# A change to a kernel

A Trainium2 kernel in raw Bass. Each change is traced through the code before it is run; then its result is given, and at the end why.

## The inputs

From the reference program:

~~~python
kernel_name = 'mk_adaln_d1_jaxref_r8_e7e124'
~~~

The reference program's inputs, by name, type and shape:

~~~text
L0_attn_hidden_states: float32 [8, 256, 128]
L0_attn_ln1_g: float32 [128]
L0_attn_ln1_b: float32 [128]
L0_attn_wq: float32 [128, 128]
L0_attn_bq: float32 [128]
L0_attn_wk: float32 [128, 128]
L0_attn_bk: float32 [128]
L0_attn_wv: float32 [128, 128]
L0_attn_bv: float32 [128]
L0_attn_wproj: float32 [128, 128]
L0_attn_bproj: float32 [128]
L0_attn_ln2_g: float32 [128]
L0_attn_ln2_b: float32 [128]
L0_attn_w1: float32 [128, 512]
L0_attn_b1: float32 [512]
L0_attn_w2: float32 [512, 128]
L0_attn_b2: float32 [128]
L0_ffn_Wg: float32 [8, 128, 128]
L0_ffn_Wu: float32 [8, 128, 128]
L0_ffn_Wd: float32 [8, 128, 128]
L0_ffn_Wr: float32 [128, 8]
L0_ffn_temperature: float32 [1]
L0_c: float32 [8, 128]
L0_wmod: float32 [128, 768]
~~~

## The kernel

This version passes the check below. Parts that the changes do not touch are left out, as marked.

~~~python
from contextlib import ExitStack
import concourse.bass as bass
from concourse import mybir
from concourse.alu_op_type import AluOpType as ALU
F32 = mybir.dt.float32
BF16 = mybir.dt.bfloat16
ACT = mybir.ActivationFunctionType
AX_X = mybir.AxisListType.X
P = 128
B, S, D = 8, 256, 128
TPB = S // P
NT = B * TPB
NH, HD = 16, 8
H2 = NH // 2
WIN = 64
PAD = WIN // 4
LINE = S + 2 * PAD
TERMS = 6
ROWS = HD * TERMS
VC = 2 * HD
FF = 4
E = 8
GT = 4
NG = NT // GT
GW = GT * P
EPS = 1e-5
SCALE = float(HD) ** -0.5
CA, SA, GA, GB = range(4)
LN1G, LN1B, BQ, BK, BV, LN2G, LN2B, B1 = range(8)
ZONE_MID = 0.36787944117144233
ZONE_LOW = 0.21231792754821915
ZONE_HIGH = 0.5
def build(nc, x, wqkvp, w1, w2, wg, wu, wd, wr, temp, c_t, wmod, cols, rows, ident, alpha, vmask,
          mones, selw, earlier, out):
    ctx = ExitStack()
    def sb(name, shape, dt=F32):
        return ctx.enter_context(nc.sbuf_tensor(name, shape, dt))
    def sem(name):
        return ctx.enter_context(nc.semaphore(name))
    ahead_by = {}
    def counts_from(s, n):
        ahead_by[s.name] = n
        return s
    def after(s, n):
        return (max(n, 0) if isinstance(n, int) else n) + ahead_by.get(s.name, 0)
    def apart(eng):
        eng.sem_inc(waits_met, 1)
    def ds(i, n):
        return slice(i, i + n) if isinstance(i, int) else bass.ds(i, n)
    with ctx:
# ... lines 51 to 125 left out
        bk = [ctx.enter_context(nc.psum_tensor(f"bank{i}", [P, 512], F32)) for i in range(8)]
        psa, psb, (psv, pst), (w0b, w1b) = bk[0:2], bk[2:4], bk[4:6], bk[6:8]
        scr = nc.dram_tensor("stack_scratch", [B, P, TERMS, 2, LINE], BF16, kind="Internal").ap()
# ... lines 129 to 153 left out
        b_done, exp_done = sem("b_done"), sem("exp_done")
        pv_done = sem("pv_done")
        pvs_ready, pt_done = sem("pvs_ready"), sem("pt_done")
        norm_step = sem("norm_step")
        ctx_done, ctxt_ready = sem("ctx_done"), sem("ctxt_ready")
        proj_done, att_ready = sem("proj_done"), sem("att_ready")
        ln2_step, ln2_root = sem("ln2_step"), sem("ln2_root")
        gate_step = sem("gate_step")
        xh2_ready = sem("xh2_ready")
        t2_done, h2t_ready = sem("t2_done"), sem("h2t_ready")
        w1_done, gelu_done = sem("w1_done"), sem("gelu_done")
        w2_done = sem("w2_done")
        resb_ready = sem("resb_ready")
        comb_step = sem("comb_step")
        ln3_step, ln3_root = sem("ln3_step"), sem("ln3_root")
        t3_done, h3t_ready = sem("t3_done"), sem("h3t_ready")
        router_done = sem("router_done")
        rt_step, rt_exp = sem("rt_step"), sem("rt_exp")
        wt_done, wt_ready = sem("wt_done"), sem("wt_ready")
        gate_done, up_done, wb_done = sem("gate_done"), sem("up_done"), sem("wb_done")
        silu_done, sw_done, hh_ready = sem("silu_done"), sem("sw_done"), sem("hh_ready")
        down_done = sem("down_done")
        fin_step = sem("fin_step")
        out_stored = sem("out_stored")
        ahead = [att_ready, ctxt_ready, proj_done, ctx_done, norm_step, exp_done, pv_done, pvs_ready, pt_done, ln2_step, h2t_ready, t2_done,
                 gelu_done, comb_step, w2_done, t3_done, silu_done, hh_ready, fin_step, sw_done, down_done]
        for s in ahead:
            counts_from(s, 1)
        counts_from(out_stored, 16)
        block = ctx.enter_context(nc.Block())
        def steps(eng, step):
            with eng.Fori(0, (B - 2) // 2) as i:
                for n in range(2):
                    step(2 * i + n, n, True, True)
            step(B - 2, 0, False, True)
            step(B - 1, 1, False, False)
        @block.sync
        def _(sp):
            def write_parts(b):
                sp.wait_ge(parts_step, after(parts_step, 3 * (b + 1)))
                apart(sp)
                dst = scr[ds(b, 1)].rearrange("b p t k n -> (b p) t k n")
                for t0, n, k, src in ((0, 3, 0, parts[:, 0:1, 0, :].broadcast_to([P, 3, LINE])),
                                      (3, 2, 0, parts[:, 1:2, 0, :].broadcast_to([P, 2, LINE])),
                                      (5, 1, 0, parts[:, 2:3, 0, :]),
                                      (0, 3, 1, parts[:, :, 1, :]),
                                      (3, 2, 1, parts[:, 0:2, 1, :]),
                                      (5, 1, 1, parts[:, 0:1, 1, :])):
                    sp.dma_start(dst[:, t0:t0 + n, k, :], src).then_inc(scr_written, 16)
            def read_stacks(b, n):
                sp.wait_ge(scr_written, after(scr_written, 96 * (b + 1)))
                apart(sp)
                sp.wait_ge(b_done, after(b_done, 8 * (b - 1)))
                apart(sp)
                for k, stack in enumerate((qst[n], kst[n])):
                    for r in range(2):
                        src = scr_rows[ds(b, 1), r, k].rearrange("b r h n -> (b r) h n")
                        sp.dma_start(stack[64 * r:64 * r + ROWS], src).then_inc(stack_ready, 16)
            def write_mrow(b, n, hf):
                sp.wait_ge(mt_ready, after(mt_ready, 2 * b + hf + 1))
                apart(sp)
                for part in range(2):
                    for half in range(2):
                        r = 2 * part + half
                        sp.dma_start(mrow[n][r:r + 1, 32 * hf:32 * hf + 32, :],
                                     mt[32 * part:32 * part + 32, WIN * half:WIN * half + WIN]
                                     ).then_inc(mrow_ready, 16)
            x_v = x.rearrange("b (k p) d -> p (b k) d", p=P)
            sp.dma_start(xs[:, 0:2], x_v[:, 0:2]).then_inc(x_first, 16)
            sp.dma_start(cts[:], c_t).then_inc(c_loaded, 16)
            sp.dma_start(wms[:], wmod.rearrange("p (c d) -> p c d", c=6)).then_inc(c_loaded, 16)
            for dst, src in ((col, cols), (row, rows.rearrange("o (r d) -> o r d", r=2).broadcast_to([P, 2, D])),
                             (idf, ident)):
                sp.dma_start(dst[:], src).then_inc(small_loaded, 16)
            sp.dma_start(xs[:, 2:NT], x_v[:, 2:NT]).then_inc(x_rest, 16)
            sp.dma_start(wa[:], wqkvp.rearrange("p (c d) -> p c d", c=4)).then_inc(wa_loaded, 16)
            for dst, src in ((alph, alpha), (vmsk, vmask), (monesf, mones)):
                sp.dma_start(dst[:], src).then_inc(small_loaded, 16)
            write_parts(0)
            read_stacks(0, 0)
            write_parts(1)
            write_mrow(0, 0, 0)
            write_mrow(0, 0, 1)
            read_stacks(1, 1)
            for dst, src in ((w1s, w1.rearrange("p (c d) -> p c d", c=FF)),
                             (w2s, w2.rearrange("(c p) d -> p c d", p=P)),
                             (wgs, wg.rearrange("e p i -> p e i")), (wus, wu.rearrange("e p i -> p e i")),
                             (wds, wd.rearrange("e p i -> p e i")), (wrs, wr),
                             (temps, temp.rearrange("(o n) -> o n", o=1).broadcast_to([P, 1])),
                             (selwf, selw), (earl, earlier.rearrange("o e f -> o e f").broadcast_to([P, E, E]))):
                sp.dma_start(dst[:], src).then_inc(late_loaded, 16)
            def step(b, n, prep, ahead):
                if ahead:
                    write_mrow(b + 1, 1 - n, 0)
                if prep:
                    write_parts(b + 2)
                    read_stacks(b + 2, n)
                if ahead:
                    write_mrow(b + 1, 1 - n, 1)
            steps(sp, step)
            out_v = out.rearrange("b (k p) d -> p (b k) d", p=P)
            with sp.Fori(0, NG // 2) as i:
                for n in range(2):
                    g = 2 * i + n
                    sp.wait_ge(fin_step, after(fin_step, 2 * g + 2))
                    apart(sp)
                    sp.dma_start(out_v[:, ds(GT * g, GT)], fin[n][:]).then_inc(out_stored, 16)
            sp.wait_ge(out_stored, after(out_stored, 16 * NG))
        @block.tensor
        def _(pe):
            def modulation(b, bank):
                pe.wait_ge(scb_ready, after(scb_ready, 1 if b < 2 else 2))
                if b >= 6:
                    pe.wait_ge(mod_ready, after(mod_ready, 2 * (b - 5)))
                pe.matmul(bank[:], scb[:, b, :], wms[:, 0:4, :], start=True, stop=True).then_inc(mod_done, 1)
            def transpose_x(b):
                pe.wait_ge(ln_dve, after(ln_dve, 14 * (b + 1)))
                for k in range(TPB):
                    m = pe.transpose(w0b[:, k * P:(k + 1) * P], x1h[:, k, :], idf[:])
                m.then_inc(xt_done, 1)
            def project_qk(b, n):
                pe.wait_ge(x1t_ready, after(x1t_ready, 2 * (b + 1)))
                pe.matmul(w0b[:, 0:LINE], wa[:, 0, :], x1t[n][:], start=True, stop=True)
                pe.matmul(w1b[:, 0:LINE], wa[:, 1, :], x1t[n][:], start=True, stop=True
                          ).then_inc(qk_done, 1)
            def project_v(b, n):
                pe.wait_ge(x1v_ready, after(x1v_ready, b + 1))
                for eo in range(2):
                    for sel in range(2):
                        j, at = 2 * eo + sel, 32 * eo + P * sel
                        m = pe.matmul(w0b[:, j * P:(j + 1) * P], x1v[n][:, at:at + P], wa[:, 2, :],
                                      start=True, stop=True)
                m.then_inc(v_done, 1)
            def spans(g):
                eo, par, sel = g // 4, g // 2 % 2, g % 2
                return par, [(half, 32 * (4 * sel + 2 * half + eo)) for half in range(2)]
            def scores_a(b, n, g):
                pe.wait_ge(stack_ready, after(stack_ready, 64 * (b + 1)))
                if g == 0:
                    pe.wait_ge(mt_ready, after(mt_ready, 2 * b))
                elif g == 1:
                    pe.wait_ge(att_ready, after(att_ready, b - 1))
                else:
                    pe.wait_ge(max_done, after(max_done, 8 * b + g - 1))
                apart(pe)
                par, halves = spans(g)
                rows_ = slice(64 * par, 64 * par + ROWS)
                for h2 in range(H2):
                    for half, at in halves:
                        m = pe.matmul(psa[g % 2][WIN * half:WIN * half + WIN, WIN * h2:WIN * h2 + WIN],
                                      qst[n][rows_, h2, at:at + WIN], kst[n][rows_, h2, at:at + WIN],
                                      start=True, stop=True)
                m.then_inc(a_done, 1)
            def scores_b(b, n, g):
                pe.wait_ge(mrow_ready, after(mrow_ready, 128 * b + 64 * (g // 4 + 1)))
                if g:
                    pe.wait_ge(exp_done, after(exp_done, 8 * b + g - 1))
                par, halves = spans(g)
                bank = psb[g % 2]
                pe.matmul(bank[:], monesb[:], mrow[n][:, H2 * g:H2 * g + H2, :], start=True, stop=False,
                          skip_group_check=True)
                rows_ = slice(64 * par, 64 * par + ROWS)
                for h2 in range(H2):
                    for half, at in halves:
                        m = pe.matmul(bank[WIN * half:WIN * half + WIN, WIN * h2:WIN * h2 + WIN],
                                      kst[n][rows_, h2, at:at + WIN], qst[n][rows_, h2, at:at + WIN],
                                      start=False, stop=True, skip_group_check=True)
                m.then_inc(b_done, 1)
            def transpose_m(b, hf, bank):
                pe.wait_ge(mp_step, after(mp_step, 4 * b + 2 * hf + 2))
                apart(pe)
                pe.transpose(bank[0:64, 0:64].bitcast(BF16), mp[:].rearrange("p a c -> p (a c)"), idb[:]
                             ).then_inc(mt_done, 1)
            def probs_v(b, n, gp):
                pe.wait_ge(exp_done, after(exp_done, 8 * b + 2 * gp + 2))
                pe.wait_ge(v_ready, after(v_ready, 4 * (b + 1)))
                pe.wait_ge(pvs_ready, after(pvs_ready, 4 * b + gp))
                eo, par = gp // 2, gp % 2
                for h2 in range(H2):
                    m = pe.matmul(psv[WIN * (h2 % 2):WIN * (h2 % 2) + WIN, P * (h2 // 2):P * (h2 // 2) + P],
                                  vb[n][:, eo, H2 * par + h2, :, :, :], prob[gp % 2][:, h2, :, :],
                                  start=True, stop=True)
                m.then_inc(pv_done, 1)
            def turn_sums(b, gp):
                pe.wait_ge(pvs_ready, after(pvs_ready, 4 * b + gp + 1))
                pe.wait_ge(norm_step, after(norm_step, 4 * (4 * b + gp)))
                for k in range(H2 // 2):
                    m = pe.transpose(pst[:, k * P:(k + 1) * P], pvs[:, k, :], idf[:])
                m.then_inc(pt_done, 1)
            def gather_context(b):
                pe.wait_ge(norm_step, after(norm_step, 16 * (b + 1)))
                for eo in range(2):
                    for half in range(2):
                        at = 32 * eo + WIN * half
                        dst = w1b[:, at:at + 2 * P].rearrange("p (s q) -> p s q", s=2)[:, :, 0:WIN]
                        m = pe.matmul(dst, ctxn[:, eo, half, :], idf[:], start=(eo == half == 0), stop=True,
                                      skip_group_check=True)
                m.then_inc(ctx_done, 1)
            def project_out(b, b_next):
                pe.wait_ge(ctxt_ready, after(ctxt_ready, b + 1))
                pe.wait_ge(max_done, after(max_done, 8 * b + 16) if b_next else after(max_done, 8 * B))
                for k in range(TPB):
                    m = pe.matmul(psa[1][:, k * P:(k + 1) * P], ctxt[:, k * P:(k + 1) * P], wa[:, 3, :],
                                  start=True, stop=True)
                m.then_inc(proj_done, 1)
            for s in ahead:
                pe.sem_inc(s, 1)
            pe.sem_inc(out_stored, 16)
            pe.wait_ge(c_loaded, after(c_loaded, 32))
            modulation(0, bk[0])
            modulation(1, bk[1])
            pe.wait_ge(sc_step, after(sc_step, 3))
            for j in range(2):
                m = pe.matmul(w0b[:, B * j:B * j + B], wms[:, 4 + j, :], sce[:, 3, :], start=True, stop=True)
            m.then_inc(modt_done, 1)
            for b in range(2, 6):
                modulation(b, bk[b])
            pe.wait_ge(small_loaded, after(small_loaded, 96))
            pe.wait_ge(wa_loaded, after(wa_loaded, 16))
            pe.wait_ge(consts, after(consts, 3))
            pe.wait_ge(modt_ready, after(modt_ready, 2))
            transpose_x(0)
            modulation(6, bk[0])
            project_qk(0, 0)
            modulation(7, bk[1])
            pe.wait_ge(qk_ready, after(qk_ready, 4))
            project_v(0, 0)
            pe.wait_ge(v_ready, after(v_ready, 4))
            transpose_x(1)
            project_qk(1, 1)
            pe.wait_ge(mod_ready, after(mod_ready, 2 * B))
            for g in range(5):
                scores_a(0, 0, g)
            pe.wait_ge(qk_ready, after(qk_ready, 8))
            transpose_m(0, 0, w1b)
            for g in range(5, 8):
                scores_a(0, 0, g)
            project_v(1, 1)
            transpose_m(0, 1, psa[0])
            scores_b(0, 0, 0)
            scores_b(0, 0, 1)
            def step(b, n, prep, ahead):
                def a(g):
                    if ahead:
                        scores_a(b + 1, 1 - n, g)
                scores_b(b, n, 2)
                probs_v(b, n, 0)
                a(0)
                scores_b(b, n, 3)
                turn_sums(b, 0)
                a(1)
                scores_b(b, n, 4)
                a(2)
                if prep:
                    pe.wait_ge(v_ready, after(v_ready, 4 * (b + 2)))
                    transpose_x(b + 2)
                probs_v(b, n, 1)
                a(3)
                if prep:
                    pe.wait_ge(ctxt_ready, after(ctxt_ready, b))
                    project_qk(b + 2, n)
                scores_b(b, n, 5)
                turn_sums(b, 1)
                a(4)
                if ahead:
                    if prep:
                        pe.wait_ge(qk_ready, after(qk_ready, 4 * (b + 3)))
                    else:
                        pe.wait_ge(v_ready, after(v_ready, 4 * (b + 2)))
                        pe.wait_ge(ctxt_ready, after(ctxt_ready, b))
                    transpose_m(b + 1, 0, w1b)
                scores_b(b, n, 6)
                probs_v(b, n, 2)
                a(5)
                scores_b(b, n, 7)
                turn_sums(b, 2)
                a(6)
                probs_v(b, n, 3)
                a(7)
                if ahead:
                    scores_b(b + 1, 1 - n, 0)
                turn_sums(b, 3)
                if ahead:
                    scores_b(b + 1, 1 - n, 1)
                if prep:
                    project_v(b + 2, n)
                if ahead:
                    pe.wait_ge(mt_ready, after(mt_ready, 2 * b + 3))
                else:
                    pe.wait_ge(ctxt_ready, after(ctxt_ready, b))
                gather_context(b)
                if ahead:
                    transpose_m(b + 1, 1, psa[0])
                project_out(b, ahead)
            steps(pe, step)
            with pe.Fori(0, NG // 2) as i:
                for n in range(2):
                    g = 2 * i + n
                    pe.wait_ge(xh2_ready, after(xh2_ready, g + 1))
                    pe.wait_ge(h2t_ready, after(h2t_ready, 2 * i))
                    for k in range(GT):
                        m = pe.transpose(psa[n][:, k * P:(k + 1) * P], xh2[n][:, k, :], idf[:])
                    m.then_inc(t2_done, 1)
            pe.wait_ge(late_loaded, after(late_loaded, 144))
            pe.wait_ge(norm_step, after(norm_step, 16 * B))
            with pe.Fori(0, NG) as g:
                pe.wait_ge(h2t_ready, after(h2t_ready, g + 1))
                for c in range(FF):
                    pe.wait_ge(gelu_done, after(gelu_done, FF * g))
                    pe.matmul(bk[2 + c][:], w1s[:, c, :], h2t[:, ds(GW * g, GW)], start=True, stop=True
                              ).then_inc(w1_done, 1)
                pe.wait_ge(comb_step, after(comb_step, 3 * g))
                pe.wait_ge(att_ready, after(att_ready, B))
                for c in range(FF):
                    pe.wait_ge(gelu_done, after(gelu_done, FF * g + c + 1))
                    for k in range(GT):
                        m = pe.matmul(bk[6][:, k * P:(k + 1) * P], gt[:, c, k * P:(k + 1) * P], w2s[:, c, :],
                                      start=(c == 0 and k == 0), stop=(c == FF - 1), skip_group_check=True)
                m.then_inc(w2_done, 1)
            def router(g):
                pe.wait_ge(h3t_ready, after(h3t_ready, 2 * (g + 1)))
                for k in range(GT):
                    t = GT * g + k
                    m = pe.matmul(bk[7][:, E * t:E * t + E], h3t[:, t * P:(t + 1) * P], wrs[:], start=True, stop=True)
                m.then_inc(router_done, 1)
            for g in range(NG):
# ... lines 480 to 495 left out
            def down(g, e):
                pe.wait_ge(hh_ready, after(hh_ready, E * g + e + 1))
                if e == 0:
                    pe.wait_ge(fin_step, after(fin_step, 2 * g))
                for k in range(GT):
                    m = pe.matmul(bk[6][:, k * P:(k + 1) * P], hh[e % 2][:, k * P:(k + 1) * P], wds[:, e, :],
                                  start=(e == 0 and k == 0), stop=(e == E - 1), skip_group_check=True)
                m.then_inc(down_done, 1)
            with pe.Fori(0, NG) as g:
                for e in range(E):
                    tokens = h3t[:, ds(GW * g, GW)]
                    pe.wait_ge(silu_done, after(silu_done, E * g + e - 1)) if e else pe.wait_ge(silu_done, after(silu_done, E * g))
                    pe.matmul(bk[e % 2][:], wgs[:, e, :], tokens, start=True, stop=True).then_inc(gate_done, 1)
                    pe.wait_ge(hh_ready, after(hh_ready, E * g + e - 1)) if e else pe.wait_ge(hh_ready, after(hh_ready, E * g))
                    apart(pe)
                    pe.matmul(bk[4 + e % 2][:], selwb[:, e, :], wt[:, ds(GW * g, GW)], start=True, stop=True
                              ).then_inc(wb_done, 1)
                    pe.matmul(bk[2 + e % 2][:], wus[:, e, :], tokens, start=True, stop=True).then_inc(up_done, 1)
                    if e:
                        down(g, e - 1)
                down(g, E - 1)
        @block.scalar
        def _(act):
            def copy_mod(b, bank):
                act.wait_ge(mod_done, after(mod_done, b + 1))
                act.activation(modb[:, ds(b, 1), CA, :], bank[:, 0:D], ACT.Identity, bias=1.0).then_inc(mod_ready, 1)
                act.activation(modb[:, ds(b, 1), SA:, :], bank[:, D:4 * D], ACT.Copy).then_inc(mod_ready, 1)
            def copy_xt(b, n):
                act.wait_ge(xt_done, after(xt_done, b + 1))
                act.wait_ge(qk_done, after(qk_done, b - 1))
                act.activation(x1t[n][:, PAD:PAD + S], w0b[:, 0:S], ACT.Identity, bias=col[:, LN1B:LN1B + 1],
                               scale=col[:, LN1G:LN1G + 1]).then_inc(x1t_ready, 1)
                ends = w0b[:, 0:2 * (S - PAD)].rearrange("p (a c) -> p a c", a=2)[:, :, 0:PAD]
                pads = x1t[n][:].rearrange("p (a c) -> p a c", a=2)
                act.activation(pads[:, 0, 0:PAD], ends[:, 0, :], ACT.Identity, bias=col[:, LN1B:LN1B + 1],
                               scale=col[:, LN1G:LN1G + 1])
                act.activation(pads[:, 1, LINE // 2 - PAD:], ends[:, 1, :], ACT.Identity,
                               bias=col[:, LN1B:LN1B + 1], scale=col[:, LN1G:LN1G + 1]).then_inc(x1t_ready, 1)
            def copy_qk(b):
                act.wait_ge(qk_done, after(qk_done, b + 1))
                act.wait_ge(parts_step, after(parts_step, 3 * b))
                act.wait_ge(scr_written, after(scr_written, 96 * b))
                act.activation(qk[:, 0, :], w0b[:, 0:LINE], ACT.Identity, bias=bqs[:], scale=SCALE
                               ).then_inc(qk_ready, 1)
                act.activation(parts[:, 0, 0, :], w0b[:, 0:LINE], ACT.Identity, bias=bqs[:], scale=SCALE
                               ).then_inc(qk_ready, 1)
                act.activation(qk[:, 1, :], w1b[:, 0:LINE], ACT.Identity, bias=col[:, BK:BK + 1]
                               ).then_inc(qk_ready, 1)
                act.activation(parts[:, 0, 1, :], w1b[:, 0:LINE], ACT.Identity, bias=col[:, BK:BK + 1]
                               ).then_inc(qk_ready, 1)
            def copy_v(b, n):
                act.wait_ge(v_done, after(v_done, b + 1))
                act.wait_ge(pv_done, after(pv_done, 4 * (b - 1)))
                for eo in range(2):
                    for half in range(2):
                        p = slice(WIN * half, WIN * half + WIN)
                        src = w0b[p, 2 * P * eo:2 * P * (eo + 1)].rearrange("p (s h d) -> p s h d", s=2, d=HD)
                        dst = vb[n][p, eo, :, :, half, 0:HD].rearrange("p h s d -> p s h d")
                        act.activation(dst, src, ACT.Copy).then_inc(v_ready, 1)
            def exp(b, n, g):
                act.wait_ge(b_done, after(b_done, 8 * b + g + 1))
                act.wait_ge(pv_done, after(pv_done, 4 * b + g // 2 - 1))
                act.activation(prob[g // 2 % 2][:, :, g % 2, :], psb[g % 2][:].rearrange("p (h q) -> p h q", h=H2),
                               ACT.Exp).then_inc(exp_done, 1)
            def copy_pv(b, gp):
                act.wait_ge(pv_done, after(pv_done, 4 * b + gp + 1))
                act.wait_ge(pt_done, after(pt_done, 4 * b + gp))
                act.activation(pvs[:], psv[:].rearrange("p (k q) -> p k q", q=P), ACT.Copy).then_inc(pvs_ready, 1)
            act.wait_ge(c_loaded, after(c_loaded, 32))
            act.activation(sce[:, 0, :], cts[:], ACT.Exp, scale=-1.0).then_inc(sc_exp, 1)
            copy_mod(0, bk[0])
            copy_mod(1, bk[1])
            act.wait_ge(modt_done, after(modt_done, 1))
            act.activation(modt[:, 0, :], w0b[:, 0:B], ACT.Copy).then_inc(modt_ready, 1)
            act.activation(modt[:, 1, :], w0b[:, B:2 * B], ACT.Identity, bias=1.0).then_inc(modt_ready, 1)
            copy_mod(2, bk[2])
            copy_mod(3, bk[3])
            act.wait_ge(small_loaded, after(small_loaded, 96))
            act.wait_ge(consts, after(consts, 11))
            act.wait_ge(consts_pool, after(consts_pool, 5))
            copy_xt(0, 0)
            copy_mod(4, bk[4])
            copy_qk(0)
            copy_v(0, 0)
            copy_mod(5, bk[5])
            copy_xt(1, 1)
            copy_mod(6, bk[0])
            copy_mod(7, bk[1])
            copy_qk(1)
            copy_v(1, 1)
            exp(0, 0, 0)
            exp(0, 0, 1)
            def step(b, n, prep, ahead):
                exp(b, n, 2)
                copy_pv(b, 0)
                exp(b, n, 3)
                exp(b, n, 4)
                if prep:
                    copy_xt(b + 2, n)
                copy_pv(b, 1)
                if prep:
                    copy_qk(b + 2)
                exp(b, n, 5)
                exp(b, n, 6)
                copy_pv(b, 2)
                exp(b, n, 7)
                copy_pv(b, 3)
                if ahead:
                    exp(b + 1, 1 - n, 0)
                    exp(b + 1, 1 - n, 1)
                act.wait_ge(ctx_done, after(ctx_done, b + 1))
                act.wait_ge(proj_done, after(proj_done, b))
                act.activation(ctxt[:], w1b[:, PAD:PAD + S], ACT.Identity, bias=col[:, BV:BV + 1]
                               ).then_inc(ctxt_ready, 1)
                if prep:
                    copy_v(b + 2, n)
            steps(act, step)
            act.wait_ge(gate_step, after(gate_step, 4))
            with act.Fori(0, NG // 2) as i:
                for n in range(2):
                    g = 2 * i + n
                    act.wait_ge(t2_done, after(t2_done, g + 1))
                    act.activation(h2t[:, ds(GW * g, GW)], psa[n][:], ACT.Identity, bias=col[:, LN2B:LN2B + 1],
                                   scale=col[:, LN2G:LN2G + 1]).then_inc(h2t_ready, 1)
            with act.Fori(0, NG) as g:
                act.wait_ge(w2_done, after(w2_done, g))
                for c in range(FF):
                    act.wait_ge(w1_done, after(w1_done, FF * g + c + 1))
                    act.activation(gt[:, c, :], bk[2 + c][:], ACT.Gelu, bias=col[:, B1 + c:B1 + c + 1]
                                   ).then_inc(gelu_done, 1)
            for g in range(NG):
                act.wait_ge(t3_done, after(t3_done, g + 1))
                for j in range(2):
                    b = 2 * g + j
                    act.activation(h3t[:, S * b:S * (b + 1)], psa[g % 2][:, S * j:S * (j + 1)], ACT.Identity,
                                   bias=modt[:, 0, b:b + 1], scale=modt[:, 1, b:b + 1]).then_inc(h3t_ready, 1)
            act.wait_ge(rt_step, after(rt_step, 1))
            act.activation(rt[1][:], rt[0][:], ACT.Exp, scale=-1.0).then_inc(rt_exp, 1)
            act.wait_ge(rt_step, after(rt_step, RT_DIST))
            act.activation(rt[2][:], rt[0][:], ACT.Exp, scale=-1.0 / 0.1).then_inc(rt_exp, 1)
            act.activation(rt[3][:], rt[0][:], ACT.Exp, scale=-1.0 / 0.3).then_inc(rt_exp, 1)
            with act.Fori(0, NG) as g:
                for e in range(E):
                    act.wait_ge(gate_done, after(gate_done, E * g + e + 1))
                    act.wait_ge(sw_done, after(sw_done, E * g + e - 1)) if e else act.wait_ge(sw_done, after(sw_done, E * g))
                    act.activation(sg[e % 2][:], bk[e % 2][:], ACT.Silu).then_inc(silu_done, 1)
        @block.gpsimd
        def _(pool):
            def root(dst, src, n, s):
                pool.tensor_tensor(dst, src, mhalf[:, 0:n], ALU.pow).then_inc(s, 1)
            def two(ap):
                return ap.rearrange("p (o d) -> p o d", o=1).broadcast_to([P, TPB, D])
            def norm_x(b):
                pool.wait_ge(ln_dve, after(ln_dve, 14 * b + 5))
                root(rs[:, 0:TPB], ve[:, 0:TPB], TPB, ln_pool)
                pool.wait_ge(ln_dve, after(ln_dve, 14 * b + 7))
                pool.wait_ge(mod_ready, after(mod_ready, 2 * (b + 1)))
                pool.tensor_tensor(h1[:], xh[:], modb[:, ds(b, 1), CA, :].broadcast_to([P, TPB, D]), ALU.mult
                                   ).then_inc(ln_pool, 1)
                pool.wait_ge(ln_pool, after(ln_pool, 5 * b + 2))
                pool.tensor_tensor(h1[:], h1[:], modb[:, ds(b, 1), SA, :].broadcast_to([P, TPB, D]), ALU.add
                                   ).then_inc(ln_pool, 1)
                pool.wait_ge(ln_pool, after(ln_pool, 5 * b + 3))
                pool.tensor_tensor(res[:, ds(TPB * b, TPB), :], h1[:], two(row[:, 0, :]), ALU.add
                                   ).then_inc(ln_pool, 1)
                pool.wait_ge(ln_dve, after(ln_dve, 14 * b + 12))
                root(rs[:, 0:TPB], ve[:, 0:TPB], TPB, ln_pool)
            def copy_x1v(b, n):
                pool.wait_ge(x1t_ready, after(x1t_ready, 2 * (b + 1)))
                pool.wait_ge(v_done, after(v_done, b - 1))
                apart(pool)
                pool.tensor_copy(x1v[n][:, PAD:PAD + S], x1t[n][:, PAD:PAD + S]).then_inc(x1v_ready, 1)
            def cut_m(b, hf):
                pool.wait_ge(max_done, after(max_done, 8 * b + 4 * hf + 4))
                pool.wait_ge(mt_done, after(mt_done, 2 * b + hf))
                apart(pool)
                src = nm[:, 4 * hf:4 * hf + 4, :].rearrange("p g h -> p (g h)")
                pool.tensor_copy(mp[:, 0, :], src).then_inc(mp_step, 1)
                pool.wait_ge(mp_step, after(mp_step, 4 * b + 2 * hf + 1))
                pool.tensor_tensor(mp[:, 1, :], src, mp[:, 0, :], ALU.subtract).then_inc(mp_step, 1)
            pool.memset(mhalf[:], -0.5).then_inc(consts_pool, 1)
            pool.memset(x1v[0][:], 0.0).then_inc(consts_pool, 1)
            pool.memset(x1v[1][:], 0.0).then_inc(consts_pool, 1)
            pool.memset(vb[0][:], 0.0).then_inc(consts_pool, 1)
            pool.memset(vb[1][:], 0.0).then_inc(consts_pool, 1)
            pool.wait_ge(consts_pool, after(consts_pool, 5))
            pool.wait_ge(small_loaded, after(small_loaded, 96))
            norm_x(0)
            norm_x(1)
            copy_x1v(0, 0)
            copy_x1v(1, 1)
            cut_m(0, 0)
            cut_m(0, 1)
            def step(b, n, prep, ahead):
                if prep:
                    norm_x(b + 2)
                if ahead:
                    cut_m(b + 1, 0)
                if prep:
                    copy_x1v(b + 2, n)
                if ahead:
                    cut_m(b + 1, 1)
                pool.wait_ge(ln2_step, after(ln2_step, 6 * (b + 1)))
                pool.tensor_tensor(rs2[:, ds(TPB * b, TPB)], ve2[:, ds(TPB * b, TPB)], mhalf[:, 0:TPB], ALU.pow
                                   ).then_inc(ln2_root, 1)
            steps(pool, step)
            pool.wait_ge(att_ready, after(att_ready, B))
            with pool.Fori(0, NG) as g:
                pool.wait_ge(comb_step, after(comb_step, 3 * g))
                pool.tensor_tensor(resb[:], res[:, ds(GT * g, GT), :],
                                   row[:, 1:2, :].broadcast_to([P, GT, D]), ALU.add).then_inc(resb_ready, 1)
                pool.wait_ge(ln3_step, after(ln3_step, 13 * g + 9))
                root(rs[:, 0:GT], ve[:, 0:GT], GT, ln3_root)
        @block.vector
        def _(dve):
            def stats(src_of, s, base, n, st_, mv_, ve_):
                apart(dve)
                for k in range(n):
                    dve.bn_stats(st_[:, k, :], src_of(k)).then_inc(s, 1)
                dve.wait_ge(s, after(s, base + n))
                apart(dve)
                for k in range(n):
                    dve.bn_aggr(mv_[:, k, :], st_[:, k, :]).then_inc(s, 1)
                dve.wait_ge(s, after(s, base + 2 * n))
                dve.tensor_scalar(ve_, mv_[:, 0:n, 1], EPS, None, ALU.add).then_inc(s, 1)
            def standard(dst, src, mean, r):
                return dve.tensor_scalar(dst, src, mean, r, ALU.subtract, ALU.mult)
            def ln_a(b):
                stats(lambda k: xs[:, ds(TPB * b + k, 1), :], ln_dve, 14 * b, TPB, st, mv, ve[:, 0:TPB])
            def ln_b(b):
                dve.wait_ge(ln_pool, after(ln_pool, 5 * b + 1))
                for k in range(TPB):
                    standard(xh[:, k, :], xs[:, ds(TPB * b + k, 1), :], mv[:, k, 0:1], rs[:, k:k + 1]
                             ).then_inc(ln_dve, 1)
            def ln_c(b):
                dve.wait_ge(ln_dve, after(ln_dve, 14 * b + 7))
                dve.wait_ge(ln_pool, after(ln_pool, 5 * b + 3))
                stats(lambda k: h1[:, k, :], ln_dve, 14 * b + 7, TPB, st, mv, ve[:, 0:TPB])
            def ln_d(b):
                dve.wait_ge(ln_pool, after(ln_pool, 5 * b + 5))
                dve.wait_ge(xt_done, after(xt_done, b))
                for k in range(TPB):
                    standard(x1h[:, k, :], h1[:, k, :], mv[:, k, 0:1], rs[:, k:k + 1]).then_inc(ln_dve, 1)
            def spread_sc(b0, n):
                dve.tensor_copy(scb[:, b0:b0 + n, :],
                                sce[:, 3, b0:b0 + n].rearrange("p (b o) -> p b o", o=1).broadcast_to([P, n, P])
                                ).then_inc(scb_ready, 1)
            def cut_qk(b, half):
                if half == 0:
                    dve.wait_ge(qk_ready, after(qk_ready, 4 * (b + 1)))
                    dve.tensor_tensor(qkr[:], qk[:], parts[:, 0], ALU.subtract).then_inc(parts_step, 1)
                else:
                    dve.wait_ge(parts_step, after(parts_step, 3 * b + 1))
                    dve.tensor_copy(parts[:, 1], qkr[:]).then_inc(parts_step, 1)
                    dve.wait_ge(parts_step, after(parts_step, 3 * b + 2))
                    dve.tensor_tensor(parts[:, 2], qkr[:], parts[:, 1], ALU.subtract).then_inc(parts_step, 1)
            def maxima(b, g):
                dve.wait_ge(a_done, after(a_done, 8 * b + g + 1))
                dve.wait_ge(mp_step, after(mp_step, 4 * (b - 1) + 2 * (g // 4) + 2))
                dve.tensor_reduce(nm[:, g, :], psa[g % 2][:].rearrange("p (h k) -> p h k", h=H2), AX_X, ALU.max,
                                  negate=True).then_inc(max_done, 1)
            def copy_mt(b, hf):
                dve.wait_ge(mt_done, after(mt_done, 2 * b + hf + 1))
                dve.wait_ge(mrow_ready, after(mrow_ready, 64 * (2 * b + hf)))
                dve.tensor_copy(mt[:], (psa[0] if hf else w1b)[0:64, 0:64].bitcast(BF16)).then_inc(mt_ready, 1)
            def normalise(b, gp):
                dve.wait_ge(pt_done, after(pt_done, 4 * b + gp + 1))
                eo, par = gp // 2, gp % 2
                base = 16 * b + 4 * gp
                sums = pst[:].rearrange("p (h w v) -> p h w v", h=H2, v=VC)
                dve.wait_ge(norm_step, after(norm_step, base))
                dve.reciprocal(rsum[:], sums[:, :, :, HD]).then_inc(norm_step, 1)
                dve.wait_ge(norm_step, after(norm_step, base + 1))
                dve.tensor_tensor(fac[:], rsum[:], alph[:, eo:eo + 1, :].broadcast_to([P, H2, 4]), ALU.mult
                                  ).then_inc(norm_step, 1)
                dve.wait_ge(norm_step, after(norm_step, base + 2))
                dve.wait_ge(ctx_done, after(ctx_done, b))
                for sel in range(2):
                    p = slice(WIN * sel, WIN * sel + WIN)
                    dst = ctxn[p, eo, :, WIN * par:WIN * par + WIN].rearrange("p f (h d) -> p f h d", d=HD)
                    src = sums[p, :, 2 * sel:2 * sel + 2, 0:HD].rearrange("p h f d -> p f h d")
                    f = fac[p, :, 2 * sel:2 * sel + 2].rearrange("p h (f o) -> p f h o", o=1)
                    dve.tensor_tensor(dst, src, f.broadcast_to([WIN, 2, H2, HD]), ALU.mult
                                      ).then_inc(norm_step, 1)
            def attention_out(b):
                dve.wait_ge(proj_done, after(proj_done, b + 1))
                dve.wait_ge(ln_pool, after(ln_pool, 5 * b + 4))
                tiles = res[:, ds(TPB * b, TPB), :]
                dve.tensor_tensor(tiles, psa[1][:, 0:S].rearrange("p (k d) -> p k d", k=TPB), tiles, ALU.add
                                  ).then_inc(att_ready, 1)
            def ln2(b):
                dve.wait_ge(att_ready, after(att_ready, b + 1))
                dve.wait_ge(ln2_step, after(ln2_step, 6 * b))
                stats(lambda k: res[:, ds(TPB * b + k, 1), :], ln2_step, 6 * b, TPB, st2, mv2,
                      ve2[:, ds(TPB * b, TPB)])
                dve.tensor_copy(mean2[:, ds(TPB * b, TPB)], mv2[:, :, 0]).then_inc(ln2_step, 1)
# ... lines 792 to 798 left out
            spread_sc(0, 2)
            dve.wait_ge(x_first, after(x_first, 16))
            ln_a(0)
            spread_sc(2, B - 2)
            dve.wait_ge(consts_pool, after(consts_pool, 1))
            ln_b(0)
            dve.wait_ge(small_loaded, after(small_loaded, 96))
            dve.tensor_copy(idb[:], idf[:]).then_inc(consts, 1)
            dve.tensor_copy(monesb[:], monesf[:]).then_inc(consts, 1)
            dve.tensor_scalar(bqs[:], col[:, BQ:BQ + 1], SCALE, None, ALU.mult).then_inc(consts, 1)
            ln_c(0)
            dve.wait_ge(consts_pool, after(consts_pool, 5))
            for n in range(2):
                for half in range(2):
                    p = slice(WIN * half, WIN * half + WIN)
                    for sel in range(2):
                        dve.tensor_copy(vb[n][p, :, :, sel, half, HD],
                                        vmsk[p, :, sel:sel + 1].broadcast_to([WIN, 2, NH])).then_inc(consts, 1)
            ln_d(0)
            dve.wait_ge(x_rest, after(x_rest, 16))
            ln_a(1)
            ln_b(1)
            ln_c(1)
            cut_qk(0, 0)
            cut_qk(0, 1)
            ln_d(1)
            cut_qk(1, 0)
            cut_qk(1, 1)
            for g in range(5):
                maxima(0, g)
            copy_mt(0, 0)
            for g in range(5, 8):
                maxima(0, g)
            copy_mt(0, 1)
            def step(b, n, prep, ahead):
                def maxima_next(*gs):
                    if ahead:
                        for g in gs:
                            maxima(b + 1, g)
                if prep:
                    ln_a(b + 2)
                maxima_next(0)
                if prep:
                    ln_b(b + 2)
                normalise(b, 0)
                maxima_next(1)
                if prep:
                    ln_c(b + 2)
                maxima_next(2)
                if prep:
                    ln_d(b + 2)
                maxima_next(3)
                normalise(b, 1)
                maxima_next(4)
                if prep:
                    cut_qk(b + 2, 0)
                if ahead:
                    copy_mt(b + 1, 0)
                if prep:
                    cut_qk(b + 2, 1)
                maxima_next(5)
                normalise(b, 2)
                maxima_next(6)
                maxima_next(7)
                normalise(b, 3)
                if ahead:
                    copy_mt(b + 1, 1)
                attention_out(b)
                ln2(b)
            steps(dve, step)
            g_v = modb[:, :, GA:, :]
            sign, size = (t[:].rearrange("p (b c d) -> p b c d", b=B, c=2) for t in (h2t, h3t))
            dve.wait_ge(mod_ready, after(mod_ready, 2 * B))
            dve.tensor_scalar(sign, g_v, 0.0, 2.0, ALU.is_ge, ALU.mult).then_inc(gate_step, 1)
            dve.scalar_tensor_tensor(out=size, in0=g_v, scalar=-1.0, in1=g_v, op0=ALU.mult, op1=ALU.max
                                     ).then_inc(gate_step, 1)
            dve.wait_ge(gate_step, after(gate_step, 2))
            dve.tensor_scalar(size, size, 0.25, None, ALU.max).then_inc(gate_step, 1)
            dve.wait_ge(gate_step, after(gate_step, 3))
            dve.scalar_tensor_tensor(out=g_v, in0=sign, scalar=1.0, in1=size, op0=ALU.subtract, op1=ALU.mult
                                     ).then_inc(gate_step, 1)
            dve.wait_ge(ln2_root, after(ln2_root, B))
            with dve.Fori(0, NG // 2) as i:
                for n in range(2):
                    g = 2 * i + n
                    dve.wait_ge(t2_done, after(t2_done, 2 * i))
                    for k in range(GT):
                        t = GT * g + k
                        m = standard(xh2[n][:, k, :], res[:, ds(t, 1), :], mean2[:, ds(t, 1)], rs2[:, ds(t, 1)])
                    m.then_inc(xh2_ready, 1)
            dve.wait_ge(t2_done, after(t2_done, NG))
            dve.wait_ge(gate_step, after(gate_step, 4))
            with dve.Fori(0, NG // 2) as i:
                for n in range(2):
                    g = 2 * i + n
# ... lines 894 to 912 left out
            def link(ins):
                did[0] += 1
                ins.then_inc(rt_step, 1)
                dve.wait_ge(rt_step, after(rt_step, did[0]))
            lo_e = [P, NT, E]
            def per_token(t):
                return t[:].rearrange("p (t o) -> p t o", o=1).broadcast_to(lo_e)
# ... lines 920 to 973 left out
            def weigh(g, e):
                dve.wait_ge(silu_done, after(silu_done, E * g + e + 1))
                dve.wait_ge(wb_done, after(wb_done, E * g + e + 1))
                dve.wait_ge(hh_ready, after(hh_ready, E * g + e))
                dve.tensor_tensor(sw[:], sg[e % 2][:], bk[4 + e % 2][:], ALU.mult).then_inc(sw_done, 1)
                dve.wait_ge(sw_done, after(sw_done, E * g + e + 1))
                dve.wait_ge(up_done, after(up_done, E * g + e + 1))
                dve.wait_ge(down_done, after(down_done, E * g + e - 1)) if e else dve.wait_ge(down_done, after(down_done, E * g))
                dve.tensor_tensor(hh[e % 2][:], sw[:], bk[2 + e % 2][:], ALU.mult).then_inc(hh_ready, 1)
            with dve.Fori(0, NG // 2) as i:
                for n in range(2):
                    g = 2 * i + n
# ... lines 986 to 996 left out
RT_DIST = 6
RT_PARTS = 32
def kernel(**inputs):
    import numpy as np
    import concourse.bacc as bacc
    from concourse.bass_utils import run_bass_kernel_spmd
    a = {k.removeprefix("L0_").removeprefix("attn_").removeprefix("ffn_"): np.asarray(v)
# ... lines 1004 to 1040 left out
    arrays = {f"in_{k}": np.ascontiguousarray(v) for k, v in arrays.items()}
    nc = bacc.Bacc("TRN2", target_bir_lowering=False, num_devices=1)
    args = [nc.dram_tensor(k, v.shape, mybir.dt.from_np(v.dtype), kind="ExternalInput").ap()
            for k, v in arrays.items()]
    args.append(nc.dram_tensor("out_x", (B, S, D), F32, kind="ExternalOutput").ap())
# ... lines 1046 to 1048 left out
~~~

## The check

Each version is built for the chip and then run in the instruction-level simulator with its race detector on. The run must end, and the outputs must be finite and agree with the reference within bounds. A version can fail by a data race, a semaphore race, a deadlock, NaN or inf, wrong values, a read of memory that it has not written, or a refusal by the build. The simulator fills memory that was never written with NaN and refuses most reads of bytes that still belong to an earlier tile.

## Change 1, to the kernel above

~~~diff
--- before.py
+++ after.py
@@ -182,11 +182,13 @@
         counts_from(out_stored, 16)
         block = ctx.enter_context(nc.Block())
         def steps(eng, step):
-            with eng.Fori(0, (B - 2) // 2) as i:
+            with eng.Fori(0, (B - 4) // 2) as i:
                 for n in range(2):
-                    step(2 * i + n, n, True, True)
-            step(B - 2, 0, False, True)
-            step(B - 1, 1, False, False)
+                    step(2 * i + n, n, True, True, True)
+            step(B - 4, 0, True, True, True)
+            step(B - 3, 1, False, True, True)
+            step(B - 2, 0, False, False, True)
+            step(B - 1, 1, False, False, False)
         @block.sync
         def _(sp):
             def write_parts(b):
@@ -242,7 +244,7 @@
                              (temps, temp.rearrange("(o n) -> o n", o=1).broadcast_to([P, 1])),
                              (selwf, selw), (earl, earlier.rearrange("o e f -> o e f").broadcast_to([P, E, E]))):
                 sp.dma_start(dst[:], src).then_inc(late_loaded, 16)
-            def step(b, n, prep, ahead):
+            def step(b, n, norm, prep, ahead):
                 if ahead:
                     write_mrow(b + 1, 1 - n, 0)
                 if prep:
@@ -392,7 +394,7 @@
             transpose_m(0, 1, psa[0])
             scores_b(0, 0, 0)
             scores_b(0, 0, 1)
-            def step(b, n, prep, ahead):
+            def step(b, n, norm, prep, ahead):
                 def a(g):
                     if ahead:
                         scores_a(b + 1, 1 - n, g)
@@ -402,16 +404,16 @@
                 scores_b(b, n, 3)
                 turn_sums(b, 0)
                 a(1)
-                scores_b(b, n, 4)
-                a(2)
                 if prep:
                     pe.wait_ge(v_ready, after(v_ready, 4 * (b + 2)))
                     transpose_x(b + 2)
+                scores_b(b, n, 4)
+                a(2)
                 probs_v(b, n, 1)
-                a(3)
                 if prep:
                     pe.wait_ge(ctxt_ready, after(ctxt_ready, b))
                     project_qk(b + 2, n)
+                a(3)
                 scores_b(b, n, 5)
                 turn_sums(b, 1)
                 a(4)
@@ -433,8 +435,6 @@
                 if ahead:
                     scores_b(b + 1, 1 - n, 0)
                 turn_sums(b, 3)
-                if ahead:
-                    scores_b(b + 1, 1 - n, 1)
                 if prep:
                     project_v(b + 2, n)
                 if ahead:
@@ -443,6 +443,7 @@
                     pe.wait_ge(ctxt_ready, after(ctxt_ready, b))
                 gather_context(b)
                 if ahead:
+                    scores_b(b + 1, 1 - n, 1)
                     transpose_m(b + 1, 1, psa[0])
                 project_out(b, ahead)
             steps(pe, step)
@@ -585,13 +586,13 @@
             copy_v(1, 1)
             exp(0, 0, 0)
             exp(0, 0, 1)
-            def step(b, n, prep, ahead):
+            def step(b, n, norm, prep, ahead):
                 exp(b, n, 2)
                 copy_pv(b, 0)
                 exp(b, n, 3)
-                exp(b, n, 4)
                 if prep:
                     copy_xt(b + 2, n)
+                exp(b, n, 4)
                 copy_pv(b, 1)
                 if prep:
                     copy_qk(b + 2)
@@ -602,11 +603,12 @@
                 copy_pv(b, 3)
                 if ahead:
                     exp(b + 1, 1 - n, 0)
-                    exp(b + 1, 1 - n, 1)
                 act.wait_ge(ctx_done, after(ctx_done, b + 1))
                 act.wait_ge(proj_done, after(proj_done, b))
                 act.activation(ctxt[:], w1b[:, PAD:PAD + S], ACT.Identity, bias=col[:, BV:BV + 1]
                                ).then_inc(ctxt_ready, 1)
+                if ahead:
+                    exp(b + 1, 1 - n, 1)
                 if prep:
                     copy_v(b + 2, n)
             steps(act, step)
@@ -685,10 +687,11 @@
             copy_x1v(0, 0)
             copy_x1v(1, 1)
             cut_m(0, 0)
+            norm_x(2)
             cut_m(0, 1)
-            def step(b, n, prep, ahead):
-                if prep:
-                    norm_x(b + 2)
+            def step(b, n, norm, prep, ahead):
+                if norm:
+                    norm_x(b + 3)
                 if ahead:
                     cut_m(b + 1, 0)
                 if prep:
@@ -827,37 +830,40 @@
             for g in range(5):
                 maxima(0, g)
             copy_mt(0, 0)
+            ln_a(2)
+            ln_b(2)
+            ln_c(2)
+            ln_d(2)
             for g in range(5, 8):
                 maxima(0, g)
             copy_mt(0, 1)
-            def step(b, n, prep, ahead):
-                def maxima_next(*gs):
+            def step(b, n, norm, prep, ahead):
+                def maxima_next(g):
                     if ahead:
-                        for g in gs:
-                            maxima(b + 1, g)
-                if prep:
-                    ln_a(b + 2)
+                        maxima(b + 1, g)
                 maxima_next(0)
-                if prep:
-                    ln_b(b + 2)
                 normalise(b, 0)
                 maxima_next(1)
+                if norm:
+                    ln_a(b + 3)
+                maxima_next(2)
+                if norm:
+                    ln_b(b + 3)
                 if prep:
-                    ln_c(b + 2)
-                maxima_next(2)
-                if prep:
-                    ln_d(b + 2)
+                    cut_qk(b + 2, 0)
                 maxima_next(3)
                 normalise(b, 1)
                 maxima_next(4)
-                if prep:
-                    cut_qk(b + 2, 0)
                 if ahead:
                     copy_mt(b + 1, 0)
                 if prep:
                     cut_qk(b + 2, 1)
+                if norm:
+                    ln_c(b + 3)
                 maxima_next(5)
                 normalise(b, 2)
+                if norm:
+                    ln_d(b + 3)
                 maxima_next(6)
                 maxima_next(7)
                 normalise(b, 3)
~~~

### Trace

1. The diff, hunk by hunk.
- `steps`: the loop now runs (8-4)//2 = 2 trips (b = 0..3). Four peeled steps follow, b = 4..7, with flags (norm, prep, ahead) = TTT, FTT, FFT, FFF.
- sync `step`: signature only.
- tensor `step`: `transpose_x(b+2)` (bank w0b, `xt_done`) moves before `scores_b 4`. `project_qk(b+2)` (w0b, w1b, `qk_done`) moves before `a(3)`. `scores_b(b+1, 1)` (psb[1], `b_done`) moves after `gather_context`.
- scalar `step`: `copy_xt(b+2)` moves before `exp 4`. `exp(b+1, 1)` moves after the `ctxt` copy.
- gpsimd: `norm_x(2)` is put between `cut_m(0,0)` and `cut_m(0,1)`. The step calls `norm_x(b+3)` under `norm`, still first.
- vector: `ln_a..ln_d(2)` go into the prologue after `copy_mt(0,0)`. In the step, `ln_a..ln_d(b+3)` are spread out: `ln_a` after `maxima_next(1)`, `ln_b` after `maxima_next(2)`, `ln_c` after `copy_mt(b+1,0)`, `ln_d` after `normalise(b,2)`. `cut_qk(b+2,0)` moves before `maxima_next(3)`.

2. Flag counts. `norm_x` and the `ln_*` calls cover 0, 1, 2 in the prologues and b+3 for b = 0..4, so 3..7: eight batches on both engines. `prep` holds for b = 0..5, giving b+2 = 2..7. `ahead` holds for b = 0..6. These totals agree with the old ones and close.

3. `ln_dve` per batch. `stats` with n = 2 adds 2 + 2 + 1 = 5, `ln_b` adds 2 (7), `ln_c` adds 5 (12), `ln_d` adds 2 (14). `ln_dve`, `mp_step` and `mt_done` are not in the `ahead` list, so `after` adds nothing to them.

4. Does the prologue run through? Vector does `maxima(0, 0..4)`, and `max_done` reaches 5. Pool `cut_m(0,0)` waits for `max_done` 4 and `mt_done` 0, then brings `mp_step` to 2. PE `transpose_m(0,0,w1b)` waits for `mp_step` 2. `copy_mt(0,0)` waits for `mt_done` 1. Next come `ln_a(2)`, `ln_b(2)` (waiting for `ln_pool` 11) and so on, while Pool sits in `norm_x(2)`, which has nothing else before it. `ln_d(2)` waits for `xt_done` 2, from `transpose_x(1)`, issued earlier. Then `maxima(0,5..7)` meet PE's `scores_a` 5..7. `cut_m(0,1)` needs `max_done` 8 and `mt_done` 1. The prologue ends with `ln_dve` = 42, `mp_step` = 4 and `mt_done` = 2.

5. Is the early `transpose_x(2)` in step 0 safe on w0b? It follows `v_ready` 8, so the scalar reads of `project_v(1)`'s output are finished, and it needs `ln_dve` 42, which has been reached. `project_qk(2)` waits for `x1t_ready` 6, after both `copy_xt(2)` reads of w0b. For w1b, the old reader `copy_mt(0,0)` is covered by `a(0)`, which waits `mt_ready` 2 before `project_qk(2)` on the same queue. This closes.

6. Do Pool and Vector still meet inside step 0? Pool begins with `norm_x(3)`. Its waits are `ln_dve` 47 (`ln_a(3)`), `ln_dve` 49 (`ln_b(3)`), `mod_ready` 8, its own `ln_pool` counts, and last `pool.wait_ge(ln_dve, after(ln_dve, 14 * b + 12))` = 54. Value 54 needs all five increments of `ln_c(3)`. Only after that does Pool issue `cut_m(1, 0)`.

7. Where is `ln_c(3)` on Vector in step 0? The order is maxima(1,0), normalise 0, maxima(1,1), ln_a(3), maxima(1,2), ln_b(3), cut_qk(2,0), maxima(1,3), normalise 1, maxima(1,4), `copy_mt(1, 0)`, cut_qk(2,1), `ln_c(3)`. So `copy_mt(1,0)` precedes it. That call begins with `dve.wait_ge(mt_done, after(mt_done, 2 * b + hf + 1))`, which is `mt_done` >= 3.

8. Who supplies the third `mt_done`? `transpose_m(0,0)` and `transpose_m(0,1)` gave two. The third is `transpose_m(b + 1, 0, w1b)` in PE's step 0, and it starts with `pe.wait_ge(mp_step, after(mp_step, 4 * b + 2 * hf + 2))` = 6 for b = 1. `mp_step` is raised only by `cut_m`: `cut_m(0,0)` and `cut_m(0,1)` gave 4, and values 5 and 6 come from `cut_m(1,0)`.

9. The ring: Pool holds `cut_m(1,0)` behind `ln_dve` 54. Vector holds `ln_c(3)`, the source of 50..54, behind `mt_done` 3. PE holds that transpose behind `mp_step` 6, which needs `cut_m(1,0)`. Could any engine pass its wait? A `wait_ge` stands in each engine's own stream, and the Trainium skill's overview says engines have separate instruction streams that synchronize only through semaphores. No other instruction raises these three semaphores in the printed lines. Left-out lines 792 to 798 lie before the Vector prologue's printed start; nothing there is guessed at.

10. Does the old order avoid the ring? There, `ln_c(b+2)` came before `maxima_next(2)`, well before `copy_mt(b+1,0)`, so Pool could leave `norm_x` and reach `cut_m(b+1,0)`. Moving `ln_c` past `copy_mt`, while `norm_x` stays first on Pool, makes the ring.

11. Does something fail before the ring? `maxima(1,0..4)` wait for `mp_step` 2, then 4, both met. `scores_a(1,1..4)` wait for `att_ready` (credit of one) and then `max_done`. `copy_qk(2)` waits for `parts_step` 6 and `scr_written` 192, both reachable. `ln_a(3)` overwrites `st`, `mv` and `ve` behind Vector's own `ln_dve` waits (39 in `ln_c(2)` for `st`, then 44 for `mv` and 46 for `ve` in `ln_a(3)`), and Pool's use of `ve` for batch 2 ended before `ln_d(2)` passed `ln_pool` 15. The moved `scores_b(1,1)` and `exp(1,1)` lie later than the stop, since PE cannot pass `transpose_m(1,0)`.

12. Forecast: the hang in step 0 is certain on every schedule, and no earlier race was found in the lines reached. Vector, PE and Pool should wait on one another for ever at `mt_done` 3, `mp_step` 6 and `ln_dve` 54.

Verdict before the run: it deadlocks (chance of passing: 3 in 100).

### Result

The version deadlocked.

~~~text
DeadlockException: Deadlock detected!
simulate(): machine quiescent with 6 timeline(s) still parked — deadlock:
  Core 0: PE waits for PL, PL waits for DVE, DVE waits for PE.
  The program has branches, so an instruction said to be still to come may never run.
  Core 0: PE is stuck at I-938 (EventSemaphore, just before kernel.py:327): mp_step (Sem130) is 4 and must be >= 6. PL I-4023 (TensorCopy, kernel.py:675) would add 1, but comes 4 instructions after I-4011, where PL is stuck; 19 more instructions would add to it.
  Core 0: PL is stuck at I-4011 (TensorTensor, kernel.py:647): ln_dve (Sem116) is 49 and must be >= 54. DVE I-4439 (BNStats, kernel.py:717) adds 1 on each pass of its loop, and DVE is stuck in that loop at I-4522; 41 more instructions would add to it.
  Core 0: DVE is stuck at I-4522 (RegisterAlu, just before kernel.py:763): mt_done (Sem131) is 2 and must be >= 3. PE I-939 (Matmult, kernel.py:327) would add 1, but comes 1 instruction after I-938, where PE is stuck; 9 more instructions would add to it.
  Core 0: ACT is stuck at I-3443 (EventSemaphore, just before kernel.py:559): b_done (Sem134) is 6 and must be >= 7. PE I-687 (Matmult, kernel.py:320) adds 1 on each pass of its loop, and PE is stuck in that loop at I-938; 45 more instructions would add to it.
  Core 0: SP is stuck at I-130 (EventSemaphore, just before kernel.py:220): mt_ready (Sem132) is 2 and must be >= 3. DVE I-4524 (TensorCopy, kernel.py:763) would add 1, but comes 1 instruction after I-4522, where DVE is stuck; 9 more instructions would add to it.
~~~

## Trying a fix

Step 9 of the trace already found this ring: PE at mp_step 4 of 6, PL at ln_dve 49 of 54, DVE at mt_done 2 of 3. Vector must issue `ln_c(b + 3)` before `copy_mt(b + 1, 0)`. `ln_b` precedes `maxima(b + 1, 3)`, so Pool's `norm_x` cannot simply follow `cut_m`.

~~~diff
--- before.py
+++ after.py
@@ -855,10 +855,10 @@
                 normalise(b, 1)
                 maxima_next(4)
+                if norm:
+                    ln_c(b + 3)
                 if ahead:
                     copy_mt(b + 1, 0)
                 if prep:
                     cut_qk(b + 2, 1)
-                if norm:
-                    ln_c(b + 3)
                 maxima_next(5)
                 normalise(b, 2)
~~~

`ln_c(3)` needs only Vector's earlier counts and `ln_pool` 18, which Pool reaches after `ln_b(3)`. It then brings `ln_dve` to 54, Pool reaches `cut_m(1,0)`, and the transpose and `copy_mt` follow. No count changes, and `ln_d` still waits for `xt_done`. The remaining risk is a race or ring in the later moved calls, such as `scores_b(b+1,1)` with `exp(b+1,1)`, which the first run never reached; their waits appear to close. Chance of passing: 89 in 100.

The patched version passed the check.

The pass confirms that the ring is gone and that the moved calls behind it, `scores_b(b + 1, 1 - n, 1)` and the matching `exp`, hold in the simulator; the patched version was not run on a chip. It cures the fault, giving up only the place of `copy_mt(b + 1, 0)` and `cut_qk(b + 2, 1)` ahead of `ln_c(b + 3)`. "Vector must issue" is too strong: by the printed waits, Pool could also issue `cut_m(b + 1, 0)` inside `norm_x`, before its last wait (not run). No run tested each hunk alone.

## Why change 1 failed

The rule comes from the code: no wait may depend on work queued behind itself, through any chain of engines. In the original kernel `ln_c(b + 2)` preceded `copy_mt(b + 1, 0)`, so Pool could leave `norm_x`. A chip would hang too (not run): the Trainium skill's page on debugging hangs lists an unsatisfiable set of semaphore waits as a usual cause.

The trace in hindsight. Steps 6 to 9 decided it, and they hold. Step 5 miscounts in passing: it says "both `copy_xt(2)` reads of w0b", but `copy_xt` reads w0b in three activations, of which the first and the third raise `x1t_ready`; the third gives the 6 that `project_qk(2)` waits for, so the step's conclusion stands. The first run also confirms step 4's closing counts: `mp_step` and `mt_done` stopped at its values, and `ln_dve` at its 42 plus the seven of `ln_a(3)` and `ln_b(3)`. Step 11's claim that the reached lines stop at nothing earlier fits that run. It left open whether the moved `scores_b(1, 1)` and `exp(1, 1)` are sound; the patched version keeps them and passes. Step 9 named the left-out lines 792 to 798 but rested nothing on them.

To carry over. When work shared by two engines is moved within one engine's order, list what the partner engine has queued behind its wait for that work. Then check that nothing now placed before the moved work needs those queued instructions, even through a third engine.
